# A change to a kernel

A Trainium2 kernel in raw Bass. Each change is traced through the code before it is run; then its result is given, and at the end why.

## The inputs

From the reference program:

~~~python
kernel_name = 'mk_macaron_d2_jaxref_r8_9ea11f'
~~~

The reference program's inputs, by name, type and shape:

~~~text
L0_attn_x: float32 [16, 512, 128]
L0_attn_W_qkv: float32 [384, 128]
L0_attn_W_o: float32 [128, 128]
L0_ffn_base_w: float32 [128, 128]
L0_ffn_base_b: float32 [128]
L0_ffn_gate_w: float32 [10, 128]
L0_ffn_lora_A: float32 [8, 16, 128]
L0_ffn_lora_B: float32 [8, 128, 16]
L1_attn_Wq: float32 [128, 128]
L1_attn_Wf: float32 [128, 128]
L1_attn_Wi: float32 [128, 128]
L1_attn_Wo: float32 [128, 128]
L1_ffn_g_shared: float32 [128]
L1_ffn_W1_s: float32 [2, 128, 512]
L1_ffn_b1_s: float32 [2, 512]
L1_ffn_W2_s: float32 [2, 512, 128]
L1_ffn_b2_s: float32 [2, 128]
L1_ffn_g_routed: float32 [128]
L1_ffn_W1_r: float32 [8, 128, 512]
L1_ffn_b1_r: float32 [8, 512]
L1_ffn_W2_r: float32 [8, 512, 128]
L1_ffn_b2_r: float32 [8, 128]
L1_ffn_centroids: float32 [128, 8]
~~~

## The kernel

This version passes the check below. Parts that the changes do not touch are left out, as marked.

~~~python
from contextlib import ExitStack
import numpy as np
import concourse.bass as bass
from concourse import mybir
ALU = mybir.AluOpType
ACT = mybir.ActivationFunctionType
AX = mybir.AxisListType
F32 = mybir.dt.float32
F32R = mybir.dt.float32r
BF16 = mybir.dt.bfloat16
U32 = mybir.dt.uint32
I32 = mybir.dt.int32
P = 128
NB, SEQ, D = 16, 512, 128
NT = SEQ // P
TILES = NB * NT
# ... lines 17 to 32 left out
class Experts:
# ... lines 34 to 39 left out
    TOKENS = NB * SEQ
# ... lines 41 to 53 left out
        self.before = sb("before", [P, P], BF16)
# ... lines 55 to 69 left out
        nc, R = self.nc, self.RING
# ... lines 71 to 88 left out
        w, R, H = self.w, self.RING, self.HID
# ... lines 90 to 123 left out
def lora_moe_stage(nc, m, name, w, x_dram=None, experts=None):
# ... lines 125 to 128 left out
    with ExitStack() as ctx:
# ... lines 130 to 176 left out
        x_done = sem("x_done")
# ... lines 178 to 272 left out
        def _(pe):
# ... lines 274 to 291 left out
            def outputs(k, n):
                if not is_first(n):
                    pe.wait_ge(x_done, n)
# ... lines 295 to 316 left out
        def _(dve):
# ... lines 318 to 337 left out
                dve.wait_ge(gates_exp, n + 1)
                dve.memset(den[:, :], 0.0)
                for t in range(G):
                    dve.max(top[:, t, :], gexp[:, t, :])
                dve.drain()
                for t in range(G):
                    dve.max_index(idx[:, t, :], top[:, t, :], gexp[:, t, :])
                dve.drain()
                dve.tensor_copy(idxf[:, :, :], idx[:, :, 0:2])
                dve.drain()
                dve.scalar_tensor_tensor(out=tw[:, :, :], in0=idxf[:, :, :], scalar=float(E_TRUE),
                                         in1=top[:, :, 0:2], op0=ALU.is_lt, op1=ALU.mult)
                iota = along(m.iota8[:, :], 1, G)
                for k, hot in enumerate((hot0, hot1)):
                    dve.tensor_tensor(hot[:, :, :], iota, along(idxf[:, :, k], 2, E_TRUE), ALU.is_equal)
                dve.drain()
                dve.tensor_tensor(den[:, :], tw[:, :, 0], tw[:, :, 1], ALU.add)
                dve.drain()
                dve.scalar_tensor_tensor(out=den[:, :], in0=den[:, :], scalar=0.0, in1=den[:, :],
                                         op0=ALU.is_le, op1=ALU.add)
                dve.drain()
                dve.reciprocal(rden[:, :], den[:, :])
                dve.drain()
                dve.scalar_tensor_tensor(out=tw[:, :, :], in0=tw[:, :, :], scalar=2.0,
                                         in1=along(rden[:, :], 2, 2), op0=ALU.mult, op1=ALU.mult)
                dve.drain()
                for k, hot in enumerate((hot0, hot1)):
                    dve.tensor_tensor(hot[:, :, :], hot[:, :, :], along(tw[:, :, k], 2, E_TRUE), ALU.mult)
                dve.drain()
                dve.tensor_tensor(ew[:, :, :], hot0[:, :, :], hot1[:, :, :], ALU.add)
                dve.drain()
                if not is_first(n):
                    dve.wait_ge(zwT_psum, n * 2)
                dve.tensor_tensor(zw[:, :, :].rearrange("p t (e r) -> p t e r", r=RANK),
                                  ps_zg[:, :, 0:P].rearrange("p t (e r) -> p t e r", r=RANK),
                                  along(ew[:, :, :], 3, RANK), ALU.mult).then_inc(zw_ready, 1)
            def residual(n):
                x = x_of[:, bass.ds(n * G + m.first, G), :]
                dve.wait_ge(biased, n + 1)
                dve.wait_ge(y_ready, n + 1)
                dve.scalar_tensor_tensor(out=x, in0=ps_y, scalar=0.5, in1=x, op0=ALU.mult,
                                         op1=ALU.add).then_inc(x_done, 1)
            def body(k, i):
                n = i * 2 + k
                if not is_last(n):
                    moments(n + 1)
                shift_gates(n)
                weigh(n)
                if not is_first(n):
                    residual(n - 1)
            if x_dram is not None:
                dve.memset(m.minus_half[:, :], -0.5)
                dve.memset(m.half[:, :], 0.5)
                dve.memset(x_of[:, 0:m.first, :], 0.0)
                dve.memset(x_of[:, m.first + TILES:m.first + TILES + 2 * NT, :], 0.0)
            moments(0)
            dve.wait_ge(weights_in, n_weights)
            dve.tensor_scalar(bias[:, :], bias[:, :], 0.5, None, ALU.mult)
            dve.drain()
            steps(dve, body)
            residual(PASSES - 1)
        running.close()
        retire(nc, sems + (experts.sems if experts is not None else []))
def attention_stage(nc, m, name, w):
    H, DH = 16, 8
    N = SEQ
    SCALE = DH ** -0.5
    RUNS = ((0, 0, 3), (1, 3, 2), (2, 5, 1))
    TERMS = 6
    K_QK = TERMS * DH
    K_ALL = K_QK + 3
    ROWS = P // 2
    GROUPS = H // 4
    HALF = H // 2
    side_of = lambda h: h % 2
    FILLS = ([(w, (h,)) for w in range(2) for h in range(4)] + [(2, (0, 2)), (2, (1, 3)), (3, (0, 2, 4, 6)), (3, (1, 3, 5, 7))]
             + [(w, (h,)) for w in range(2) for h in range(4, 8)] + [(2, (4, 6)), (2, (5, 7))])
    SCORES = [FILLS[l ^ 1] for l in range(len(FILLS))]
    RING = len(FILLS)
    UNITS = 2 * RING
# ... lines 418 to 427 stand in the diff
        def sb(n, shape, dt=F32):
            return ctx.enter_context(nc.sbuf_tensor(f"{name}_{n}", shape, dt))
        def sem(n):
            sems.append(ctx.enter_context(nc.semaphore(f"{name}_{n}")))
            return sems[-1]
        w_proj = sb("w_proj", [P, 4, P])
        w_v = sb("w_v", [P, P])
        w_o = sb("w_o", [P, P])
        cos = sb("cos", [P, N])
        sin = sb("sin", [P, N])
        ident_b = sb("ident_b", [P, P], BF16)
        mask_qk = sb("mask_qk", [P, 2, P + ROWS], BF16)
        mask_kq = sb("mask_kq", [P, 2, P + ROWS], BF16)
        stats = sb("stats", [P, NT, 6])
        mv = sb("mv", [P, NT, 2])
        var_eps = sb("var_eps", [P, NT])
        rstd = sb("rstd", [P, NT])
        xn = sb("xn", [P, NT, P])
        xT = sb("xT", [P, N])
        rot = [sb("q_rot", [P, N]), sb("k_rot", [P, N])]
        rot_sin = [sb("q_rot_sin", [P, N]), sb("k_rot_sin", [P, N])]
        spread = nc.dram_tensor(f"{name}_spread", (2, 2, TERMS, 2, 2, DH, HALF // 2, N), BF16, kind="Internal").ap()
        parts = [sb("qparts", [P, 3, N], BF16), sb("kparts", [P, 3, N], BF16)]
        v_new = sb("v_new", [P, NT, P])
        qs = [sb(f"qs{k}", [P, H // 2, N], BF16) for k in range(2)]
        ks = [sb(f"ks{k}", [P, H // 2, N], BF16) for k in range(2)]
        v_aug = [sb(f"v_aug{k}", [P, NT, H, V_W]) for k in range(2)]
        rowmax = sb("rowmax", [P, NT, H])
        mparts = [sb(f"mparts{f}", [P, NT, P], BF16) for f in range(2)]
        mT = [sb(f"mT{f}", [3 * HALF, N], BF16) for f in range(2)]
        probs = sb("probs", [P, RING, N])
        oT = sb("oT", [P, N])
        inv = sb("inv", [P, NT, 4])
        o_tok = sb("o_tok", [P, NT, P])
        o_tokT = sb("o_tokT", [P, N])
        zero = sb("zero", [P, NT, HALF])
        junk = sb("junk", [P, 4])
        weights_in = sem("weights_in")
        stacks_set = [sem(f"stacks_set{k}") for k in range(2)]
        var_ready = sem("var_ready")
        rstd_ready = sem("rstd_ready")
        xn_ready = sem("xn_ready")
        xT_psum = sem("xT_psum")
        xT_ready = sem("xT_ready")
        proj_psum = sem("proj_psum")
        rope_read = sem("rope_read")
        rot_used = sem("rot_used")
        parts_out = [sem(f"parts_out{side}") for side in range(2)]
        v_psum = sem("v_psum")
        v_read = sem("v_read")
        v_ready = sem("v_ready")
        stack_in = [sem(f"stack_in{f}") for f in range(2)]
        score_psum = sem("score_psum")
        max_read = sem("max_read")
        mparts_ready = sem("mparts_ready")
        mT_psum = sem("mT_psum")
        mT_ready = sem("mT_ready")
        m_in = [sem(f"m_in{f}") for f in range(2)]
        exp_psum = sem("exp_psum")
        exp_ready = sem("exp_ready")
        pv_done = sem("pv_done")
        o_read = sem("o_read")
        oT_psum = sem("oT_psum")
        o_norm = sem("o_norm")
        o_tokT_psum = sem("o_tokT_psum")
        o_tokT_ready = sem("o_tokT_ready")
        out_psum = sem("out_psum")
        x_done = sem("x_done")
        ps_exp = [m.psum[:, 0, :], m.psum[:, 1, :]]
        ps_score = [m.psum[:, 2, :], m.psum[:, 3, :], m.psum[:, 4, :]]
        ps_o = m.psum[:, 5, :]
        is_first = lambda n: isinstance(n, int) and n == 0
        score_bank = lambda n, j: (ps_score + ps_exp)[j % 5] if is_first(n) else ps_score[j % 3]
        ps_a, ps_b = m.psum[:, 6, :], m.psum[:, 7, :]
        tiles = lambda bank: bank.rearrange("p (t c) -> p t c", c=P)
        ps_mT = m.psum[:, 6, 0:N // 2].bitcast(BF16)
        x_of = m.x
        BODIES = NB // 2
        BLOCKS = 2 * 2
        PARTS = 16 * len(RUNS)
# ... lines 508 to 511 left out
        def _(sp):
# ... lines 513 to 532 left out
            def maxima(f, k, n):
                sp.wait_ge(mT_ready, n * 2 + (f + 1))
# ... lines 535 to 555 left out
            for f in range(2):
                sp.wait_ge(stack_in[f], 16 * BLOCKS * (NB + 2))
            sp.wait_ge(m_in[0], 32 * (NB + 1))
            sp.wait_ge(m_in[1], 32 * NB)
# ... lines 560 to 604 left out
            split(2, 1)
            for f in range(2):
                pool.memset(mparts[f][:, :, 3 * HALF:P], 0.0)
            pool.memset(zero[:, :, :], 0.0)
            pool.drain()
            split_maxima(0, 0)
            with pool.Fori(0, BODIES) as i:
                for k in range(2):
                    split_maxima(1, i * 2 + k)
                    inverse_std(i * 2 + (k + 3))
                    split(i * 2 + (k + 3), i * 2 + (k + 2))
                    split_maxima(0, i * 2 + (k + 1))
        @block.scalar
        def _(act):
            def turn(count):
                act.wait_ge(xT_psum, count)
                act.activation(xT[:, :], ps_a, ACT.Copy).then_inc(xT_ready, 1)
            def read_v(count):
                act.wait_ge(v_psum, count)
                act.activation(v_new[:, :, :], tiles(ps_a), ACT.Copy).then_inc(v_read, 1)
            act.activation(junk[:, 2:3], m.half[:, 0:1], ACT.Exp).then_inc(exp_ready, 1)
            act.activation(junk[:, 3:4], m.half[:, 0:1], ACT.Exp).then_inc(exp_ready, 1)
            act.activation(junk[:, 1:2], m.half[:, 0:1], ACT.Exp).then_inc(o_read, 1)
            act.drain()
            def values(k):
                act.activation(v_aug[k][:, :, :, 0:DH], v_new[:, :, :].rearrange("p t (h d) -> p t h d", d=DH),
                               ACT.Copy).then_inc(v_ready, 1)
            for s in range(2):
                turn(s + 1)
                read_v(s + 1)
                act.drain()
                if s == 0:
                    act.wait_ge(stacks_set[0], 4)
                    values(0)
            act.wait_ge(stacks_set[1], 4)
            def end_of(s):
                act.wait_ge(pv_done, s * GROUPS + 2)
                act.wait_ge(oT_psum, s * 4 + 1)
                act.activation(oT[:, :], ps_o, ACT.Copy).then_inc(o_read, 1)
            def tokens_of(s):
                act.wait_ge(o_tokT_psum, s + 1)
                act.activation(o_tokT[:, :], ps_a, ACT.Copy).then_inc(o_tokT_ready, 1)
            with act.Fori(0, BODIES) as i:
                for k in range(2):
                    s = i * 2 + k
                    def read_o(g):
                        act.wait_ge(pv_done, s * GROUPS + (g + 3))
                        act.wait_ge(oT_psum, s * 4 + (g + 2))
                        act.activation(oT[:, :], ps_o, ACT.Copy).then_inc(o_read, 1)
                    for j in range(UNITS):
                        f, (kt, heads) = j // RING, FILLS[j % RING]
                        n = len(heads) * width_of(kt)
                        act.wait_ge(exp_psum, s * UNITS + (j + 1))
                        if j % RING == 0:
                            act.wait_ge(pv_done, s * GROUPS + (2 * f + 1))
                        if j % RING == WIDE:
                            act.wait_ge(pv_done, s * GROUPS + (2 * f + 2))
                        act.activation(probs[:, j % RING, 0:n], ps_exp[j % 2][:, 0:n], ACT.Exp,
                                       scale=SCALE).then_inc(exp_ready, 1)
                        if j == A_LAST_O:
                            end_of(s)
                        if j == A_VALUES:
                            values(1 - k)
                        if j == A_TOKENS:
                            tokens_of(s)
                        if j == A_TURN:
                            turn(s + 3)
                        if j == A_V:
                            read_v(s + 3)
                        if j in A_O:
                            read_o(A_O.index(j))
            end_of(NB)
            tokens_of(NB)
        @block.tensor
        def _(pe):
            def turn(count):
                pe.wait_ge(xn_ready, count)
                for t in range(NT):
                    last = pe.transpose(ps_a[:, t * P:(t + 1) * P], xn[:, t, :], m.ident[:, :])
                last.then_inc(xT_psum, 1)
# ... lines 685 to 691 stand in the diff
                pe.matmul(ps_b, w_proj[:, 2 * side + 1, :], xT[:, :], start=True, stop=True).then_inc(proj_psum, 1)
            def values(count):
                pe.wait_ge(rope_read, count * 4)
                for t in range(NT):
                    last = pe.matmul(ps_a[:, t * P:(t + 1) * P], xT[:, t * P:(t + 1) * P], w_v[:, :],
                                     start=True, stop=True)
                last.then_inc(v_psum, 1)
            def products(out, stationary, moving, k, rows, fill, base, tile_of, spread_of):
                w, heads = fill
                n, r = width_of(w), side_of(heads[0])
                for a, hh in enumerate(heads):
                    at = (base + hh) // 2
                    last = pe.matmul(out[:, a * n:(a + 1) * n], stationary[k][r * ROWS:r * ROWS + rows, at, tile_of(w)],
                                     moving[k][r * ROWS:r * ROWS + rows, at, spread_of(w)], start=(a == 0), stop=False)
            def mask(out, table, fill, part, at):
                w, heads = fill
                n, r = width_of(w), side_of(heads[0])
                tile = out[:, 0:len(heads) * n].rearrange("p (a c) -> p a c", c=n)[:, :, at:at + ROWS]
                rows = slice(r * ROWS, (r + 1) * ROWS)
                return pe.matmul(tile, table[rows, part, 0:P], along(table[rows, part, P:P + ROWS], 1, len(heads)),
                                 start=False, stop=(part == 1))
            last_tile = lambda w: slice((NT - 1 - w) * P, (NT - w) * P)
            first_keys = lambda w: slice(0, width_of(w))
            own_tile = lambda w: slice(w * P, (w + 1) * P)
            later = lambda w: slice(w * P, N)
            def score_free(n, j):
                if not is_first(n):
                    pe.wait_ge(max_read, n * UNITS + max(j, min(j + 1, 2)))
                elif j >= 5:
                    pe.wait_ge(max_read, j - 2)
                if j % RING == 0:
                    pe.wait_ge(stack_in[j // RING], n * (16 * BLOCKS) + 16 * BLOCKS)
            def score_products(k, n, j):
                products(score_bank(n, j), qs, ks, k, K_QK, SCORES[j % RING], HALF * (j // RING), last_tile, first_keys)
            def score_mask(n, j, part):
                fill = SCORES[j % RING]
                last = mask(score_bank(n, j), mask_qk, fill, part, width_of(fill[0]) - P + part * ROWS)
                if part == 1:
                    last.then_inc(score_psum, 1)
            def turn_maxima(f, n):
                pe.wait_ge(mparts_ready, n * 2 + (f + 1))
                for t in range(NT):
                    last = pe.transpose(ps_mT[:, t * P:(t + 1) * P], mparts[f][:, t, :], ident_b[:, :])
                last.then_inc(mT_psum, 1)
            def turn_last_o(s):
                pe.wait_ge(o_read, s * 4 + 2)
                for t in range(NT):
                    last = pe.transpose(ps_b[:, t * P:(t + 1) * P], oT[:, t * P:(t + 1) * P], m.ident[:, :])
                last.then_inc(oT_psum, 1)
# ... lines 741 to 752 stand in the diff
                last.then_inc(out_psum, 1)
            for k in range(2):
                turn(k + 1)
                if k == 0:
                    pe.wait_ge(weights_in, N_WEIGHTS)
                else:
                    pe.wait_ge(v_read, 1)
                project(0, k + 1)
                project(1, k + 1)
                values(k + 1)
                if k == 0:
                    pe.wait_ge(v_read, 1)
            pe.wait_ge(v_read, 2)
            for j in range(UNITS):
                score_free(0, j)
                score_products(0, 0, j)
                for part in range(2):
                    score_mask(0, j, part)
            turn_maxima(0, 0)
            pe.wait_ge(mT_ready, 1)
            for s in range(NB):
                k = s % 2
                def exponent_free(j):
                    pe.wait_ge(exp_ready, s * UNITS + (j + 1))
                    if j % RING == 0:
                        pe.wait_ge(m_in[j // RING], s * 32 + 32)
                def exponent_products(j):
                    products(ps_exp[j % 2], ks, qs, k, K_ALL, FILLS[j % RING], HALF * (j // RING), own_tile, later)
                def exponent_mask(j, part):
                    last = mask(ps_exp[j % 2], mask_kq, FILLS[j % RING], part, part * ROWS)
                    if part == 1:
                        last.then_inc(exp_psum, 1)
                def weigh(s, g):
                    f, of = g // 2, g % 2
                    pe.wait_ge(exp_ready, s * UNITS + (2 + f * RING + G_END[of]))
                    if g == 0:
                        pe.wait_ge(v_ready, s + 1)
                    pe.wait_ge(o_read, s * 4 + (g + 2))
                    for kt in range(NT):
                        n = width_of(kt)
                        fills = {h: (l, a * n) for l, (w, heads) in enumerate(FILLS) if w == kt
                                 for a, h in enumerate(heads)}
                        for hh in range(4):
                            l, at = fills[4 * of + hh]
                            last = pe.matmul(ps_o[32 * hh:32 * hh + 32, kt * P:N], v_aug[s % 2][:, kt, 4 * g + hh, :],
                                             probs[:, l, at:at + n], start=(kt == 0),
                                             stop=(kt == NT - 1), tile_position=(0, 32 * hh))
                    last.then_inc(pv_done, 1)
                weigh_at = {f * RING + G_END[of] + 2: 2 * f + of for f in range(2) for of in range(2) if 2 * f + of < GROUPS - 1}
                def turn_o(g):
# ... lines 803 to 808 stand in the diff
                        last = pe.transpose(ps_b[:, t * P:(t + 1) * P], oT[:, t * P:(t + 1) * P], m.ident[:, :])
                    last.then_inc(oT_psum, 1)
                for j in range(UNITS):
                    exponent_free(j)
                    exponent_products(j)
                    score_free(s + 1, j)
                    score_products(1 - k, s + 1, j)
                    for part in range(2):
                        exponent_mask(j, part)
                        score_mask(s + 1, j, part)
                    if j == E_WEIGH and s > 0:
# ... lines 820 to 841 stand in the diff
                    if j in E_O:
                        turn_o(E_O.index(j))
            weigh(NB - 1, GROUPS - 1)
            pe.wait_ge(o_norm, NB * 4)
            turn_last_o(NB)
            turn_tokens(NB)
            project_out(NB)
        @block.vector
        def _(dve):
            def moments(tile):
                for t in range(NT):
                    dve.bn_stats(stats[:, t, :], x_of[:, tile + (t + m.first), :])
                dve.drain()
                for t in range(NT):
                    dve.bn_aggr(mv[:, t, :], stats[:, t, :])
                dve.drain()
                dve.tensor_scalar(var_eps[:, :], mv[:, :, 1], LN_EPS, None, ALU.add).then_inc(var_ready, 1)
            def normalise_x(tile, count):
                dve.wait_ge(rstd_ready, count)
                for t in range(NT):
                    last = dve.tensor_scalar(xn[:, t, :], x_of[:, tile + (t + m.first), :], mv[:, t, 0:1], rstd[:, t:t + 1],
                                             ALU.subtract, ALU.mult)
                last.then_inc(xn_ready, 1)
            def rotate(side, count, tables=(0, 1)):
                if 0 in tables:
                    dve.wait_ge(proj_psum, count * 2 + (side - 1))
                    if not isinstance(count, int) or count > 1:
                        dve.wait_ge(rot_used, count * 2 + (side - 3))
                    dve.tensor_tensor(rot[side][:, :], ps_a, cos[:, :], ALU.mult).then_inc(rope_read, 1)
                if 1 in tables:
                    dve.tensor_tensor(rot_sin[side][:, :], ps_b, sin[:, :], ALU.mult).then_inc(rope_read, 1)
            def row_max(n, j):
                f, (w, heads) = j // RING, SCORES[j % RING]
                h = f * HALF + side_of(heads[0]) * HALF // 2 + heads[0] // 2
                dve.wait_ge(score_psum, n * UNITS + (j + 1))
                if j % RING == 0 and not is_first(n):
                    dve.wait_ge(mparts_ready, n * 2 + (f - 1))
                dve.tensor_reduce(rowmax[:, NT - 1 - w, h:h + len(heads)],
                                  score_bank(n, j)[:, 0:len(heads) * width_of(w)].rearrange("p (a c) -> p a c", a=len(heads)),
                                  AX.X, ALU.max).then_inc(max_read, 1)
            def read_maxima(f, n):
                dve.wait_ge(mT_psum, n * 2 + (f + 1))
                dve.tensor_copy(mT[f][:, :], ps_mT[0:3 * HALF]).then_inc(mT_ready, 1)
            def normalise(o, channels, count):
                dve.wait_ge(oT_psum, count)
                dve.reciprocal(inv[:, :, :], o[:, :, :, DH])
                dve.drain()
                dve.tensor_tensor(o_tok[:, :, channels].rearrange("p t (h d) -> p t h d", d=DH),
                                  o[:, :, :, 0:DH], along(inv[:, :, :], 3, DH), ALU.mult).then_inc(o_norm, 1)
            o_heads = tiles(ps_b).rearrange("p t (h c) -> p t h c", c=V_W)
            channels_of = lambda g: slice(4 * DH * g, 4 * DH * (g + 1))
            def add_out(s):
                dve.wait_ge(out_psum, s + 1)
                x = x_of[:, bass.ds(s * NT + m.first - NT, NT), :]
                dve.tensor_tensor(x, tiles(ps_b), x, ALU.add).then_inc(x_done, 1)
            dve.memset(rowmax[:, 0, 0:1], 0.0).then_inc(max_read, 1)
            dve.memset(rowmax[:, 0, 1:2], 0.0).then_inc(max_read, 1)
            dve.memset(rowmax[:, 0, 2:3], 0.0).then_inc(x_done, 1)
            dve.memset(rowmax[:, 0, 3:4], 0.0).then_inc(x_done, 1)
            dve.memset(ps_o, 1.0).then_inc(pv_done, 1)
            dve.memset(oT[:, 0:1], 0.0).then_inc(pv_done, 1)
            dve.memset(o_tok[:, :, :], 0.0).then_inc(oT_psum, 1)
            dve.drain()
            for s in range(2):
                moments(s * NT)
                normalise_x(s * NT, s + 1)
                if s == 0:
                    set_stacks(dve, 0)
                    dve.wait_ge(weights_in, N_WEIGHTS)
                rotate(0, s + 1)
                rotate(1, s + 1)
            set_stacks(dve, 1)
            for j in range(UNITS):
                row_max(0, j)
            read_maxima(0, 0)
            with dve.Fori(0, BODIES) as i:
                for k in range(2):
                    s = i * 2 + k
                    for j in range(UNITS):
                        row_max(s + 1, j)
                        if j == 1:
                            moments((s + 2) * NT)
                        if j == V_LAST_O:
                            normalise(o_heads, channels_of(3), s * 4 + 2)
                        if j == V_MAXIMA:
# ... lines 927 to 934 stand in the diff
                            rotate(1, s + 3, (j - V_K,))
# ... lines 936 to 941 stand in the diff
            add_out(NB)
        running.close()
        retire(nc, sems)
def expert_stage(nc, m, name, ex, out=None):
    G = NT
    S = TILES // G
    N = G * P
    E_S, E_R, C, HID = ex.E_S, ex.E_R, ex.C, ex.HID
    SHARED = S * E_S
    BLOCKS = ex.BLOCKS
    UNITS = SHARED + BLOCKS
    GROUPS = S // 2
    X_RING, XS_RING, IN_RING, W_RING, ROW_RING, OUT_RING = 6, 9, 4, 3, 3, 6
    LINE = ex.LINE
    PASS = 8
    item_of = lambda u: u // E_S if u < SHARED else S + u - SHARED
    last_unit = lambda q: E_S * q + E_S - 1 if q < S else SHARED + q - S
    turn_at = {r: (3 * (r - 1) + 1) // 2 if r else -1 for r in range(S)}
    tile_turned = {u: r for r, u in turn_at.items()}
    logits_at = {turn_at[r] + 1: r for r in range(S)}
    exp_at = {turn_at[2 * g + 1] + 2: g for g in range(GROUPS)}
    best_at = {turn_at[2 * g + 1] + 3: g for g in range(GROUPS)}
    rank_at = {turn_at[2 * g + 1] + 5: g for g in range(GROUPS)}
    moments_at = {r - 3: r for r in range(3, S)}
    prepare_at = {turn_at[r] - 2: r for r in range(2, S)}
    normalise_at = {turn_at[r] - 1: r for r in range(2, S)}
    totals_at = max(rank_at) + 1
    misc = sorted([(u, "logits", r) for u, r in logits_at.items()] + [(u, "rank", g) for u, g in rank_at.items()]
                  + [(totals_at, "totals", 0)])
    misc_count = {(kind, n): k for k, (_, kind, n) in enumerate(misc)}
    assert len({u for u, _, _ in misc}) == len(misc) and totals_at < SHARED
    with ExitStack() as ctx:
        sems = []
        def sb(n, shape, dt=F32):
            return ctx.enter_context(nc.sbuf_tensor(f"{name}_{n}", shape, dt))
        def sem(n):
            sems.append(ctx.enter_context(nc.semaphore(f"{name}_{n}")))
            return sems[-1]
        w_shared = sb("w_shared", [P, E_S, ex.ROW], F32R)
        w_ring = sb("w_ring", [P, W_RING, ex.ROW], F32R)
        zeros = sb("zeros", [P, G, LINE])
        stats = sb("stats", [P, G, 6])
        mv = sb("mv", [P, TILES, 2])
        var_eps = sb("var_eps", [P, S, 2, G])
        inv = sb("inv", [P, S, 2, G])
        shift = sb("shift", [P, S, G])
        ratio = sb("ratio", [P, S, G])
        rms = sb("rms", [P, S, G])
        keep = sb("keep", [P, S, G])
        keep_shift = sb("keep_shift", [P, S, G])
        b2_sum = sb("b2_sum", [P, 1])
        xs = sb("xs", [P, XS_RING, G, LINE])
        xT = sb("xT", [P, 2, N])
        xTh = sb("xTh", [P, X_RING, N], F32R)
        xTl = sb("xTl", [P, X_RING, N], F32R)
        x_in = sb("x_in", [P, IN_RING, G, LINE])
        logit = sb("logit", [P, 2 * G, E_R])
        score = sb("score", [P, 2 * G, E_R])
        ssum = sb("ssum", [P, 2 * G])
        top = sb("top", [P, 2 * G, 8])
        idx = sb("idx", [P, 2 * G, 8], U32)
        best = sb("best", [P, 2 * G, 2])
        gk = ex.gk
        hot = sb("hot", [P, 2, 2 * G, E_R], BF16)
        hot_both = sb("hot_both", [P, 2 * G, E_R], BF16)
        hot_count = sb("hot_count", [P, E_R])
        counts = sb("counts", [P, 2, E_R], BF16)
        place = sb("place", [P, 2 * G, E_R])
        chosen = sb("chosen", [P, 2, 2 * G, E_R])
        place_of = sb("place_of", [P, 2, 2 * G])
        rows = sb("rows", [P, GROUPS, 2, 2 * G], U32)
        total = sb("total", [P, E_R])
        over = sb("over", [P, E_R, 16])
        blocks = sb("blocks", [P, E_R])
        upto = sb("upto", [P, E_R, E_R])
        block_end = sb("block_end", [P, E_R])
        block_start = sb("block_start", [P, E_R])
        per_block = sb("per_block", [P, 3, BLOCKS, E_R])
        expert_at = sb("expert_at", [P, BLOCKS])
        rows_before = sb("rows_before", [P, BLOCKS])
# ... lines 1022 to 1057 left out
        x_done = sem("x_done")
# ... lines 1059 to 1073 left out
        with nc.Block() as block:
# ... lines 1075 to 1254 left out
            def _(pe):
# ... lines 1256 to 1316 left out
                def turn_out(q):
                    pe.wait_ge(yT_ready, q + 1)
                    if q >= 1:
                        if q <= S:
                            pe.wait_ge(x_done, q)
# ... lines 1322 to 1361 left out
            def _(dve):
# ... lines 1363 to 1500 left out
                def residual(i):
                    dve.wait_ge(outT_psum, i + 1)
                    dve.wait_ge(x_scaled, i + 1)
                    dve.scalar_tensor_tensor(out=x_tiles(i), in0=tiles(ps_out), scalar=0.5, in1=x_tiles(i), op0=ALU.mult,
                                             op1=ALU.add).then_inc(x_done, 1)
# ... lines 1506 to 1559 left out
def gla_stage(nc, m, name, w, ex):
# ... lines 1561 to 1565 left out
    with ExitStack() as ctx:
# ... lines 1567 to 1635 left out
        def _(sp):
# ... lines 1637 to 1639 left out
            for s in range(NB):
# ... lines 1641 to 1648 left out
        BODIES = NB // 2
# ... lines 1650 to 1748 left out
        def _(pe):
# ... lines 1750 to 1819 left out
            output(0, NB, (0, 1, 2, 3))
        @block.vector
        def _(dve):
# ... lines 1823 to 1895 left out
            residual(NB)
# ... lines 1897 to 1905 left out
        m.psum = ctx.enter_context(nc.psum_tensor("psum", [P, 8, PSUM_BANK], F32))
# ... lines 1907 to 1989 left out
def kernel(**inputs):
# ... lines 1991 to 1997 left out
    out = nc.dram_tensor("out_0", (NB, SEQ, D), F32, kind="ExternalOutput").ap()
    build(nc, c, out)
    return run_bass_kernel_spmd(nc, [arrays], core_ids=[0]).results[0]["out_0"]
~~~

## The check

Each version is built for the chip and then run in the instruction-level simulator with its race detector on. The run must end, and the outputs must be finite and agree with the reference within bounds. A version can fail by a data race, a semaphore race, a deadlock, NaN or inf, wrong values, a read of memory that it has not written, or a refusal by the build. The simulator fills memory that was never written with NaN and refuses most reads of bytes that still belong to an earlier tile.

## Change 1, to the kernel above

~~~diff
--- before.py
+++ after.py
@@ -418,10 +418,10 @@
     G_END = (12, RING)
     WIDE = 10
     width_of = lambda w: (NT - w) * P
-    E_WEIGH, E_LAST_O, E_MAXIMA, E_TOKENS, E_OUT, E_TURN, E_Q, E_K, E_V, E_HALF = 1, 5, 5, 8, 10, 11, 13, 17, 22, 29
-    A_LAST_O, A_VALUES, A_TOKENS, A_TURN, A_V = 2, 6, 9, 12, 24
-    V_LAST_O, V_MAXIMA, V_NORM, V_OUT, V_Q, V_K, V_HALF_READ = 6, 7, 8, 11, 14, 18, 31
-    E_O, A_O, V_O = (21, 30, 41), (16, 26, 38), (23, 32, 43)
+    E_WEIGH, E_LAST_O, E_MAXIMA, E_TOKENS, E_OUT, E_TURN, E_Q, E_K, E_V, E_HALF = 1, 5, 7, 23, 28, 10, 12, 16, 20, 29
+    A_LAST_O, A_VALUES, A_TOKENS, A_TURN, A_V = 2, 6, 24, 11, 21
+    V_LAST_O, V_MAXIMA, V_NORM, V_OUT, V_Q, V_K, V_HALF_READ = 6, 8, 8, 29, 13, 17, 31
+    E_O, A_O, V_O = (25, 32, 41), (16, 27, 38), (26, 34, 43)
     V_W = 32
     with ExitStack() as ctx:
         sems = []
@@ -685,7 +685,7 @@
             def project(side, count):
                 if side == 0:
                     pe.wait_ge(xT_ready, count)
-                    pe.wait_ge(x_done, count)
+                    pe.wait_ge(x_done, count - (1 if count > 2 else 0))
                 else:
                     pe.wait_ge(rope_read, count * 4 - 2)
                 pe.matmul(ps_a, w_proj[:, 2 * side, :], xT[:, :], start=True, stop=True)
@@ -741,12 +741,14 @@
             def turn_tokens(s):
                 pe.wait_ge(o_norm, s * 4 + 1)
                 if s < NB:
-                    pe.wait_ge(mT_ready, s * 2 + 2)
+                    pe.wait_ge(v_read, s + 3)
                 for t in range(NT):
                     last = pe.transpose(ps_a[:, t * P:(t + 1) * P], o_tok[:, t, :], m.ident[:, :])
                 last.then_inc(o_tokT_psum, 1)
             def project_out(s):
                 pe.wait_ge(o_tokT_ready, s + 1)
+                if s < NB:
+                    pe.wait_ge(o_norm, s * 4 + 2)
                 for t in range(NT):
                     last = pe.matmul(ps_b[:, t * P:(t + 1) * P], o_tokT[:, t * P:(t + 1) * P], w_o[:, :],
                                      start=True, stop=True)
@@ -803,6 +805,8 @@
                     pe.wait_ge(o_read, s * 4 + (2 + g + 1))
                     if g > 0:
                         pe.wait_ge(o_norm, s * 4 + (g + 1))
+                        if g == 1:
+                            pe.wait_ge(x_done, s + 3)
                     else:
                         pe.wait_ge(rope_read, (s + 3) * 4)
                     for t in range(NT):
@@ -820,22 +824,24 @@
                         weigh(s - 1, GROUPS - 1)
                     if j in weigh_at:
                         weigh(s, weigh_at[j])
+                    if j == E_LAST_O:
+                        turn_last_o(s)
                     if j == E_MAXIMA:
                         turn_maxima(1, s)
-                    if j == E_LAST_O:
-                        turn_last_o(s)
-                    if j == E_TOKENS:
-                        turn_tokens(s)
-                    if j == E_OUT:
-                        project_out(s)
                     if j == E_TURN:
+                        pe.wait_ge(mT_ready, s * 2 + 2)
                         turn(s + 3)
                     if j == E_Q:
+                        pe.wait_ge(o_norm, s * 4 + 1)
                         project(0, s + 3)
                     if j == E_K:
                         project(1, s + 3)
                     if j == E_V:
                         values(s + 3)
+                    if j == E_TOKENS:
+                        turn_tokens(s)
+                    if j == E_OUT:
+                        project_out(s)
                     if j == E_HALF:
                         pe.wait_ge(v_read, s + 3)
                         turn_maxima(0, s + 1)
@@ -927,8 +933,6 @@
                             read_maxima(1, s)
                         if j == V_NORM:
                             normalise_x((s + 2) * NT, s + 3)
-                        if j == V_OUT:
-                            add_out(s)
                         if j in (V_Q, V_Q + 1):
                             rotate(0, s + 3, (j - V_Q,))
                         if j in (V_K, V_K + 1):
@@ -936,6 +940,8 @@
                         if j in V_O:
                             g = V_O.index(j)
                             normalise(o_heads, channels_of(g), s * 4 + (g + 3))
+                        if j == V_OUT:
+                            add_out(s)
                         if j == V_HALF_READ:
                             read_maxima(0, s + 1)
             normalise(o_heads, channels_of(3), NB * 4 + 2)
~~~

### Trace

1. The diff in order.
 - Constants: positions on PE, ACT and DVE move. E_MAXIMA 7, E_TOKENS 23, E_OUT 28, E_TURN 10, E_Q 12, E_K 16, E_V 20, with A_, V_ and the O lists to match.
 - `project`: the x_done threshold drops by one for count > 2.
 - `turn_tokens`: the mT_ready wait becomes v_read s+3 (ps_a, bank 6).
 - `project_out`: gains o_norm s*4+2 (ps_b, bank 7).
 - `turn_o(1)`: gains x_done s+3.
 - PE body: blocks are reordered; mT_ready is waited before `turn`, and o_norm s*4+1 before `project(0)`.
 - DVE body: `add_out` moves behind `normalise`.

2. Sizes and reach. FILLS has 22 entries, so RING=22 and UNITS=44. `weigh_at` gives g0 at 14, g1 at 24, g2 at 36, and g3 runs at 1 of the next s. `exponent_free(j)` needs exps through j-2, two increments being given beforehand. `score_free` needs row_max through about j-3. An ACT item behind unit j may therefore wait on a PE item at j+2 or earlier, and a DVE item on one at j+3 or earlier.

3. Counts. oT_psum: one initial; turn_last_o(s) makes s*4+2, turn_o(0..2) make +3, +4, +5. o_norm: last_o +1, then +2, +3, +4. pv_done: 2 initial, weigh(s,g) makes s*4+g+3. x_done: 2 initial, add_out(s) makes s+3.

4. Is bank 6 always free when rewritten? Trip s:
 - PE 7 turn_maxima(1,s). The last reader is read_maxima(0,s), at DVE 31 of s-1. PE unit 7 has waited for max_read (s+1)*44+7, later in DVE order. For s=0, `pe.wait_ge(mT_ready, 1)` covers it.
 - PE 10 turn waits `mT_ready, s*2+2`, made at DVE 8.
 - PE 12 project waits xT_ready s+3, ACT 11 having copied.
 - PE 16 waits rope_read (s+3)*4-2 (DVE 14), and PE 20 waits (s+3)*4 (DVE 18).
 - PE 23 turn_tokens waits v_read s+3 (ACT 21).
 - PE 29 turn_maxima(0,s+1) follows project_out at 28, whose o_tokT_ready s+1 shows ACT 24 has read the tokens.
 Every rewrite has its reader's increment.

5. Is bank 7 always free?
 - PE 5 turn_last_o(s) waits only o_read. The reader to protect is normalise g2 at DVE 43 of s-1. `score_free(s+1, 5)` waits max_read (s+1)*44+5, that is row_max(s+1,2), which DVE executes after 43. For s=0 the prelude's rotations precede the row_max increments in the same way.
 - PE 12: o_norm s*4+1, from DVE 6.
 - PE 25 turn_o(0): rope_read (s+3)*4.
 - PE 28: the new o_norm s*4+2, from DVE 26.
 - PE 32 turn_o(1): x_done s+3, from add_out at DVE 29; its old o_norm s*4+2 is also met.
 - PE 41: o_norm s*4+3, from DVE 34.

6. Does the lowered x_done wait in `project` expose anything? It used to protect ps_b from add_out(s), which stood before it. Now project_out(s) comes at 28, after the project, and add_out(s-1) is already required at turn_o(1) of s-1. For s=0, project(0,3) waits for 2, both initial. Prelude counts 1 and 2 are unchanged. It closes.

7. Does o_tok still hold the right block at PE 23? Channels 0..2 of s-1 come from DVE 26, 34 and 43 of s-1, and channel 3 from DVE 6 of s. The next write is DVE 26 of s, which waits oT_psum s*4+3. turn_o(0) at PE 25 signals that after the token transposes, and the Trainium skill's page "TensorE: Matmul & The Clock Gate" states that matmuls complete in program order. With channel 3 finished under o_norm s*4+1, the content is exactly block s-1. At s=0 the zero memset and the initial ps_o of ones give finite values, as those writers are untouched.

8. o_tokT and xT. ACT 24 rewrites o_tokT after o_tokT_psum s+1, which follows project_out(s-1) in PE order. ACT 11 rewrites xT after xT_psum s+3, which follows values(s+2). v_new: ACT 21 writes it, and values at ACT 6 of the next body reads it; the values read before, at ACT 6, is covered because ACT 21 waits v_psum s+3 from PE 20, where PE had waited for exps through unit 18, which come after that read. v_aug[1-k] was last read by weigh(s-1,3), and end_of at ACT 2 waited pv_done s*4+2.

9. oT: read_o(0) at ACT 16 waits oT_psum s*4+2. read_o(1) at ACT 27 waits s*4+3, from PE 25. read_o(2) at ACT 38 waits s*4+4, from PE 32. The pv_done thresholds s*4+3, +4, +5 come from PE 14, 24 and 36. No transposed buffer is overwritten early.

10. Can any pair block? ACT 11 on PE 10, ACT 21 on PE 20, ACT 24 on PE 23, ACT 27 on PE 25, ACT 38 on PE 36: all reachable. DVE 6 on PE 5, 8 on 7, 13 on 12, 17 on 16, 26 on 25, 29 on 28, 31 on 29, 34 on 32, 43 on 41: likewise. In reverse, PE 10 needs DVE 8, PE 12 needs ACT 11 and DVE 6, PE 16 needs DVE 14, PE 20 needs DVE 18, PE 23 needs ACT 21, PE 28 needs DVE 26 and ACT 24, PE 32 needs DVE 29 and ACT 27. Each of those precedes its waiter. PE 24's weigh(s,1) needs o_read s*4+3 from ACT 16.

11. Pool's parts: rotate comes a unit earlier and waits rot_used (s+3)*2-3 for side 0, from the previous body's split. Split still precedes split_maxima(0,s+1), consumed at PE 29, after rope_read at 18. The bodies of split and the sync queue's stack copies are left out; the printed calls keep their order.

12. x and moments: add_out(s) writes block s-1 while moments(s+2) and normalise_x read block s+2, on the same engine. The moved `if` has no bearing on unit 29, which is not in V_O.

13. Tail, s=NB: PE waits o_norm 64, and turn_last_o makes oT_psum 66, matching the final normalise. turn_tokens waits 65. Both `s < NB` waits are skipped, so o_norm 66, which would never come, is not asked for. Bank 6's last reader, DVE 31, precedes the 64th o_norm. add_out(15) was awaited at turn_o(1), and out_psum 17 serves add_out(16).

14. Weighing: every new wait is on a count with one incrementing engine and a reachable maker. The riskiest new access is project_out at 28, writing ps_b between two head transposes. It is fenced in front by `pe.wait_ge(o_norm, s * 4 + 2)` and behind by `pe.wait_ge(x_done, s + 3)`. The forecast is a pass, with some doubt left for unprinted queues.

Verdict before the run: it passes the check (chance of passing: 88 in 100).

### Result

The version passed the check.

## Why change 1 passed

A near version failed with a data race:

~~~text
PsumBankConflict: PSUM bank conflict (core 0): PE WRITE(psum) and the earlier Activation READ(psum) both use PSUM bank 6, partitions 0-31, and nothing orders them: the earlier instruction is Activation instruction #139 and engine PE is only synchronized with Activation instructions through #138.
Prior Instruction I-2684 : ACT Activation wait:S[attn_v_psum]>=R[Activation_tmp_2681] out=[dt.float32@attn_v_new_set:[[512, 128], [1, 512]]] in=[dt.float32@psum_set+3072:[[4096, 128], [1, 512]], 0, 1, 0] func=ActivationFunctionType.Copy  update:S[attn_v_read]++1
[cut]
~~~

From that version to this one:

~~~diff
--- before.py
+++ after.py
@@ -742,5 +742,5 @@
                 pe.wait_ge(o_norm, s * 4 + 1)
                 if s < NB:
-                    pe.wait_ge(mT_ready, s * 2 + 2)
+                    pe.wait_ge(v_read, s + 3)
                 for t in range(NT):
                     last = pe.transpose(ps_a[:, t * P:(t + 1) * P], o_tok[:, t, :], m.ident[:, :])
@@ -748,4 +748,6 @@
             def project_out(s):
                 pe.wait_ge(o_tokT_ready, s + 1)
+                if s < NB:
+                    pe.wait_ge(o_norm, s * 4 + 2)
                 for t in range(NT):
                     last = pe.matmul(ps_b[:, t * P:(t + 1) * P], o_tokT[:, t * P:(t + 1) * P], w_o[:, :],
@@ -804,4 +806,6 @@
                     if g > 0:
                         pe.wait_ge(o_norm, s * 4 + (g + 1))
+                        if g == 1:
+                            pe.wait_ge(x_done, s + 3)
                     else:
                         pe.wait_ge(rope_read, (s + 3) * 4)
@@ -826,6 +830,8 @@
                         turn_maxima(1, s)
                     if j == E_TURN:
+                        pe.wait_ge(mT_ready, s * 2 + 2)
                         turn(s + 3)
                     if j == E_Q:
+                        pe.wait_ge(o_norm, s * 4 + 1)
                         project(0, s + 3)
                     if j == E_K:
~~~

The easiest place to break is bank 6 behind the V projection. At unit 20 `values(s + 3)` writes `ps_a`. ACT reads it after its unit 21 through `read_v(s + 3)`, which increments `v_read`. At unit 23 `turn_tokens(s)` writes `ps_a` again. The line `pe.wait_ge(v_read, s + 3)` puts that write behind the read.

The near version had `pe.wait_ge(mT_ready, s * 2 + 2)` there. DVE raises that count at unit 8, so it says nothing about ACT's later copy. The message shows this pair: an ACT `Copy` waiting on `attn_v_psum`, writing `attn_v_new_set`, updating `attn_v_read`, against a PE write in bank 6. PE was synchronized only through Activation #138, and the read is #139.

In the starting kernel `turn_tokens` stood at unit 8, before `values` at 22. Its bank 6 predecessor was the maxima transpose, which `mT_ready` covered. After `values`, the next writer waited on `v_read` at `E_HALF`.

The deciding rule is in the message: two engines in one PSUM bank and partitions need an order. The Trainium skill's page "PSUM — Partial Sum Buffer" states the same hazard by bank and quadrant. The passing version's behaviour on a chip is not run.

The trace in hindsight. The forecast was right. Step 4 decided it, with "PE 23 turn_tokens waits v_read s+3 (ACT 21)", the edge whose absence the near run reports. Recounted: `weigh_at` gives units 14, 24 and 36, and `score_free(s + 1, 5)` implies `row_max(s + 1, 2)`, since two increments are given beforehand. Step 14 ranked a bank 7 write as riskiest, while the near run's message concerns bank 6, already closed in step 4. Step 11 rested on the left-out bodies of `split` and the stack copies. The pass settles that doubt for the simulator only.

To carry over. When a PE write to a shared PSUM bank is moved past other users of that bank, find the new last reader before it and check that the waits ahead of it cover that reader, as a wait on its own increment does, not only the reader at the old place.
